# Wavelet-gated token mixing, windowed attention and an MLP over sixteen images

A Trainium2 kernel in raw Bass, and a series of changes to it. Each change is traced through the code, then its result is given.

The kernel runs as a software pipeline of slots: every engine walks the same slot numbers, `OFF` and `TOFF` say in which slot a stage of an image or of an image pair falls, and `run_slots` unrolls the first and last slots around a loop. The GpSimd engine does most of the wavelet work, the tensor engine does projections, scores, attention and MLP products, and the vector and scalar engines empty PSUM and do the softmax and most normalization steps. Two weight groups are scaled and split into high and low fp16 parts: `weights_max`, a sum on the tensor engine into `w_sum_ps`, `weights_scale`, then the split. The two banks of `ps_g` are shared by ten stages, and `wait_bank` looks back along `GENERAL` for the last product in a bank and waits until it has been read. Semaphores that count per image, head or pair order most of the rest.

## The inputs

The reference program's inputs, by name, type and shape:

~~~text
x: float32 [16, 256, 256, 1]
L0_tok_Wa: float32 [1024, 1]
L0_tok_ba: float32 [1]
L0_tok_Wd1: float32 [3072, 3]
L0_tok_bd1: float32 [3]
L0_tok_Wd2: float32 [12288, 3]
L0_tok_bd2: float32 [3]
L0_tok_Wd3: float32 [49152, 3]
L0_tok_bd3: float32 [3]
L0_attn_Wq: float32 [256, 256]
L0_attn_bq: float32 [256]
L0_attn_Wk: float32 [256, 256]
L0_attn_bk: float32 [256]
L0_attn_Wv: float32 [256, 256]
L0_attn_bv: float32 [256]
L0_ffn_w1: float32 [1024, 256]
L0_ffn_b1: float32 [1024]
L0_ffn_w2: float32 [256, 1024]
L0_ffn_b2: float32 [256]
~~~

## The kernel

This version passes the check below. Parts that the changes do not touch are left out, as marked.

~~~python
from contextlib import ExitStack
import concourse.bass as bass
from concourse import mybir
ALU = mybir.AluOpType
ACT = mybir.ActivationFunctionType
AX_X = mybir.AxisListType.X
F32 = mybir.dt.float32
BF16 = mybir.dt.bfloat16
FP16 = mybir.dt.float16
FP8 = mybir.dt.float8e4
I32 = mybir.dt.int32
P = 128
IMAGES = 16
PAIRS = IMAGES // 2
TOK = 256
E = 256
HEADS = 16
HD = E // HEADS
W = 64
HID = 4 * E
EPS = 1e-5
BIG = 3.0e38
PARTS = ((0, 0), (0, 1), (0, 2), (1, 0), (1, 1), (2, 0))
KROWS = HD * len(PARTS)
VW = HD + 1
XC = 8 * 128
D1, D2, D3, DA = 0, 768, 960, 1008
OFF = dict(load_h=-6, ln1_stats=-4, ln1_rstd=-3, ln1_norm=-2, n1_hi=-2, n1_lo=-1, tr1=0, qt=1, q_rest=3, q_mid=4,
           q_low=5, put_q=6, kt=3, k_rest=5, k_mid=6, k_low=7, put_k=8, get0=8, get1=12, sa=12, v=12, v_again=13, max0=16, mt0=18,
           max1=20, mt1=22, load_res=22, sb=20, pv=21, ae0=25, ae1=29, res=30, ln2_stats=31, ln2_rstd=32, ln2_norm=33,
           n2_hi=34, n2_lo=35, tr2=36, up0=37, up1=38, up2=39, up3=40, down=42, out_add=45, store=46)
TOFF = dict(x_load=-28, wave_cols=-23, wave_rows=-22, wave_2=-21, wave_3=-20, dot0=-21, dot1=-21, dot2=-18, dots_2=-18,
            dots_3=-17, sums=-17, logits=-16, expo=-15, gates=-15, scale_deep=-14, scale_1=-13, merge_3=-13, merge_2=-12,
            merge_lo=-11, merge_hi=-10, merge_even=-9, merge_odd=-8, h_store=-7)
FIRST_SLOT = min(TOFF.values())
FIRST_ROUND, LAST_ROUND = 3, 6
LAST_SLOT = 8 * (IMAGES - 1) + max(OFF.values())
W_GROUPS = (dict(max=-8, sum=-7, scale=-7, split=-6, matrices=(0, 3)),
            dict(max=20, sum=22, scale=22, split=24, matrices=(3, 4)))
WARM_UP = {20: 12}
W2_SLOT = 27
GENERAL = ((0, 0, "up3", 0), (0, 1, "tr1", 1), (1, 1, "qt", 0), (2, 0, "down", 1), (3, 0, "kt", 0), (4, 0, "tr2", 1),
           (4, 1, "v", 0), (5, 0, "up0", 1), (6, 0, "up1", 0), (7, 0, "up2", 1))
BANK = {name: bank for _, _, name, bank in GENERAL}
HI_LO = ((0, 0), (0, 1), (1, 0))
N_SCALE = 2.0 ** 11
W_TOP = 2.0 ** 14
W_LEAST = 2.0 ** -100
class Image:
    def __init__(self, r, c):
        self.r, self.c = r, c
        self.par = c % 2
        self.static = isinstance(r, int)
    def count(self, per, add=0):
        k = per * self.c + add
        return k if self.static else self.r * (2 * per) + k
    def half(self, per, add=0):
        k = per * (self.c // 2) + add
        return k if self.static else self.r * per + k
    def past(self, n):
        return not self.static or self.c >= n
    def back(self, n):
        return Image(self.r, self.c - n)
class Slot:
    def __init__(self, r, s):
        self.r, self.s = r, s
        self.static = isinstance(r, int)
    def image(self, off):
        c, rest = divmod(self.s - off, 8)
        if rest or (self.static and not 0 <= c < IMAGES):
            return None
        return Image(self.r, c)
    def stage(self, name):
        return self.image(OFF[name])
    def heads(self, name):
        for j in range(8):
            i = self.image(OFF[name] + j)
            if i is not None:
                yield i, j
    def pair(self, name):
        k, rest = divmod(self.s - TOFF[name], 16)
        if rest or (self.static and not 0 <= k < PAIRS):
            return None
        return Pair(self.r, k)
class Pair:
    def __init__(self, r, k):
        self.r, self.k = r, k
        self.static = isinstance(r, int)
    def count(self, per, add=0):
        k = per * self.k + add
        return k if self.static else self.r * per + k
    def index(self):
        return self.k if self.static else self.r + self.k
    def past(self, n):
        return not self.static or self.k >= n
def run_slots(engine, body):
    for s in range(FIRST_SLOT, 16 * FIRST_ROUND):
        body(Slot(0, s))
    with engine.Fori(FIRST_ROUND, LAST_ROUND) as r:
        for s in range(16):
            body(Slot(r, s))
    for s in range(16 * LAST_ROUND, LAST_SLOT + 1):
        body(Slot(0, s))
def build(nc, x, wqkv, w1, w2, wtok, small, rows, consts, bf16_ones, out):
    h_dram = nc.dram_tensor("h_dram", [IMAGES, TOK, E], F32, kind="Internal").ap()
    qk_dram = nc.dram_tensor("qk_dram", [2, 2, 3, E, TOK], BF16, kind="Internal").ap()
    with ExitStack() as ctx:
        def sb(name, shape, dt=F32):
            return ctx.enter_context(nc.sbuf_tensor(name, shape, dt))
        def ps(name, shape):
            return ctx.enter_context(nc.psum_tensor(name, shape, F32))
        def sem(name):
            return ctx.enter_context(nc.semaphore(name))
# ... lines 114 to 151 left out
        logit_max = sb("logit_max", [P, 3])
        expo = sb("expo", [P, 10])
        gate_den = sb("gate_den", [P, 4])
        gate = sb("gate", [P, 10])
        apx3 = det[:, DA:DA + 16].rearrange("p (a b) -> p a b", a=1)
        def bands(at, rows_):
            n = rows_ * 16 * rows_
            return [det[:, at + b * n:at + (b + 1) * n].rearrange("p (a b) -> p a b", a=rows_) for b in range(3)]
        det1, det2, det3 = bands(D1, 4), bands(D2, 2), bands(D3, 1)
        h1 = sb("h1", [P, 2, 2, E])
        stats = sb("stats", [P, 2, 6])
# ... lines 163 to 177 left out
        probs = sb("probs", [P, 4, 320])
        den = sb("den", [P, 2, 8])
        rden = sb("rden", [P, 2, 8])
        att = sb("att", [P, 2, E])
        res = sb("res", [P, 2, 2, E])
        h2 = sb("h2", [P, 2, 2, E])
        stats2 = sb("stats2", [P, 2, 6])
        mean_var2 = sb("mean_var2", [P, 2, 2])
        var_eps2 = sb("var_eps2", [P, 2])
        rstd2 = sb("rstd2", [P, 2])
        n2 = sb("n2", [P, 2, E])
        n2_16 = sb("n2_16", [P, 2, 2, E], FP16)
        n2t = sb("n2t", [P, 2, 2, TOK], FP16)
        hid_q = sb("hid_q", [P, HID // P, TOK], FP8)
        mlp_q = sb("mlp_q", [P, 2, E], FP16)
        final = sb("final", [P, 2, E])
        ps_a = ps("ps_a", [P, 2, 512])
        ps_b = ps("ps_b", [P, 2, 512])
        ps_o = ps("ps_o", [P, 2, 512])
        ps_g = ps("ps_g", [P, 2, 512])
        row_ps = [ps_o[:, g, 384:512].bitcast(BF16)[0:8, :] for g in range(2)]
        w_sum_ps = ps_g[:, BANK["up1"], 0:4]
        sums_ps = ps_g[:, BANK["up3"], 0:10]
        w_in = sem("w_in")
        tok_w_in = sem("tok_w_in")
        const_in = sem("const_in")
        x_in = sem("x_in")
        h_stored = sem("h_stored")
        h1_in = [sem(f"h1_in{k}") for k in range(2)]
        res_in = [sem(f"res_in{k}") for k in range(2)]
        qk_put = [sem(f"qk_put{k}") for k in range(2)]
        qk_got = [[sem(f"qk_got{g}{k}") for k in range(2)] for g in range(2)]
        row_in = [[sem(f"row_in{g}{k}") for k in range(2)] for g in range(2)]
        stored = sem("stored")
        S = {n: sem(n) for n in (
            "vals_set", "w_ready", "w_abs_in", "w_sum_done", "w_scale_in", "w_hi", "w_lo",
            "cols_split", "waved", "waved_deep", "dotted", "sums_done", "logits_in", "logits_ok", "expo_done", "scaled", "scaled_deep", "merged",
            "stats1", "rstd1_ready", "n1_ready", "tr1_done", "n1t_ready", "qt_done", "kt_done",
            "q_full", "k_full", "q_high", "k_high", "n1_hi", "n1_lo", "n2_hi", "n2_lo", "scale1", "scale2", "q_rest", "k_rest", "q_mid", "k_mid", "q_low", "k_low",
            "v_done", "vals_in", "vals_ready", "sa_done", "max_done", "neg_max_ready", "mt_done", "row_ready", "ghost_ready",
            "sb_done", "exp_done", "pv_done", "att_half", "h2_ready", "stats2_ready", "rstd2_ready", "n2_ready",
            "tr2_done", "n2t_ready", "up_done", "relu_done", "down_done", "mlp_ready", "final_ready", "pool_step", "eps1", "eps2")}
        emptied = {"tr1": ("n1t_ready", 1, 0), "qt": ("q_full", 1, 0), "kt": ("k_full", 1, 0), "v": ("vals_in", 1, 0),
                   "tr2": ("n2t_ready", 1, 0),
                   "up0": ("relu_done", 4, 0), "up1": ("relu_done", 4, 1), "up2": ("relu_done", 4, 2),
                   "up3": ("relu_done", 4, 3), "down": ("mlp_ready", 1, 0)}
        def wait_bank(pe, slot, stage):
            bank = BANK[stage]
            order = [(s, n) for s, _, n, b in GENERAL if b == bank]
            at = [n for _, n in order].index(stage)
            for back in range(1, 60):
                turn, k = divmod(at - back, len(order))
                s8, name = order[k]
                when = slot.s - slot.s % 8 + 8 * turn + s8
                if slot.static and not 0 <= (when - OFF[name]) // 8 < IMAGES:
                    continue
                sem_name, per, add = emptied[name]
                pe.wait_ge(S[sem_name], Slot(slot.r, when).stage(name).count(per, add + 1))
                return
        def wait_all(engine, *waits):
            ready = [(semaphore, value if isinstance(value, int) else engine.to_reg(value)) for semaphore, value in waits]
            for semaphore, value in ready:
                engine.wait_ge(semaphore, value)
        def wavelet(engine, TT, slot, mine):
            def split_rows(lo, hi, dets, apx):
                TT(apx, lo[:, 0::2, :], lo[:, 1::2, :], ALU.add)
                TT(dets[0], lo[:, 0::2, :], lo[:, 1::2, :], ALU.subtract)
                TT(dets[1], hi[:, 0::2, :], hi[:, 1::2, :], ALU.add)
                return TT(dets[2], hi[:, 0::2, :], hi[:, 1::2, :], ALU.subtract)
            def split_cols(src, lo, hi):
                TT(lo, src[:, :, 0::2], src[:, :, 1::2], ALU.add)
                return TT(hi, src[:, :, 0::2], src[:, :, 1::2], ALU.subtract)
            def merge_rows(a, b, dst):
                TT(dst[:, 0::2, :], a, b, ALU.add)
                TT(dst[:, 1::2, :], a, b, ALU.subtract)
            def merge_cols(lo, hi, dst, op, odd):
                TT(dst[:, :, odd::2], lo, hi, op)
# ... lines 255 to 275 left out
            if (p := slot.pair("merge_3")) is not None and mine(p):
                engine.wait_ge(S["scaled_deep"], p.count(1, 1))
                merge_rows(apx3, det3[0], lo3)
                merge_rows(det3[1], det3[2], hi3)
# ... lines 280 to 290 left out
            if (p := slot.pair("merge_lo")) is not None and mine(p):
                engine.wait_ge(S["scaled"], p.count(1, 1))
                merge_rows(apx1[:], det1[0], low)
            if (p := slot.pair("merge_hi")) is not None and mine(p):
# ... lines 295 to 303 left out
        with nc.Block() as block:
            @block.sync
            def _(sp):
                def load_tokens(dst, image, semaphore):
                    src = h_dram[image.c if image.static else image.r * 2 + image.c]
                    sp.dma_start(dst, src.rearrange("(b p) e -> p b e", p=P)).then_inc(semaphore, 16)
                def weights():
                    sp.dma_start(wtok_sb[:], wtok).then_inc(tok_w_in, 16)
                    sp.dma_start(consts_sb[:], consts).then_inc(const_in, 16)
                    sp.dma_start(small_sb[:], small).then_inc(w_in, 16)
                    sp.dma_start(rows_sb[:], rows).then_inc(const_in, 16)
                    sp.dma_start(wqkv_sb[:], wqkv).then_inc(w_in, 16)
                    for k in range(2):
                        sp.dma_start(stack[1][KROWS:KROWS + 1, k].rearrange("p h t -> p (h t)").bitcast(F32),
                                     bf16_ones[k:k + 1, :]).then_inc(w_in, 16)
                    sp.dma_start(w1_sb[:], w1).then_inc(w_in, 16)
                    sp.dma_start(w2_raw[:], w2).then_inc(w_in, 16)
# ... lines 321 to 377 left out
            def _(pool):
# ... lines 379 to 381 left out
                pool.drain()
                def inverse_std(mv, ve, rs, chain, chain2, i, done):
                    nc.gpsimd.tensor_tensor(ve[:], mv[:, :, 1], eps[:], ALU.add).then_inc(chain, 1)
                    pool.wait_ge(chain, i.count(1, 1))
                    nc.gpsimd.tensor_tensor(ve[:], ve[:], minus_half[:], ALU.pow).then_inc(chain2, 1)
                    pool.wait_ge(chain2, i.count(1, 1))
                    nc.gpsimd.tensor_tensor(rs[:], ve[:], n_scale[:], ALU.mult).then_inc(done, 1)
                def body(slot):
                    if (i := slot.stage("ln1_rstd")) is not None:
# ... lines 391 to 408 left out
                    if (i := slot.stage("res")) is not None:
                        pool.wait_ge(S["att_half"], i.count(2, 2))
                        pool.wait_ge(res_in[i.par], i.half(16, 16))
                        if i.past(2):
                            pool.wait_ge(S["final_ready"], i.count(1, -1))
                        nc.gpsimd.tensor_tensor(h2[:, i.par], att[:], res[:, i.par], ALU.add).then_inc(S["h2_ready"], 1)
                    if (i := slot.stage("out_add")) is not None:
                        pool.wait_ge(S["mlp_ready"], i.count(1, 1))
                        if i.past(1):
                            pool.wait_ge(stored, i.count(16))
                        nc.gpsimd.tensor_tensor(final[:], mlp_q[:], h2[:, i.par], ALU.add).then_inc(S["final_ready"], 1)
                    wavelet(pool, nc.gpsimd.tensor_tensor, slot, lambda p: not (p.static and p.k == 0))
                run_slots(pool, body)
            @block.scalar
            def _(act):
                def body(slot):
                    def wait_up():
                        for n in range(4):
                            if (i := slot.stage(f"up{n}")) is not None:
                                act.wait_ge(S["up_done"], i.count(4, n + 1))
                                if n == 0 and i.past(1):
                                    act.wait_ge(S["down_done"], i.count(1))
                    if (p := slot.pair("expo")) is not None:
                        act.wait_ge(S["logits_ok"], p.count(1, 1))
                        nc.scalar.activation(expo[:], logit[:], ACT.Exp).then_inc(S["expo_done"], 1)
                    def row_out(g):
                        if (i := slot.stage(f"mt{g}")) is not None:
                            act.wait_ge(S["mt_done"], i.count(2, g + 1))
                            if i.past(1):
                                act.wait_ge(row_in[g][1 - i.par], i.back(1).half(16, 16))
                            nc.scalar.activation(neg_max_row[:, g, :], row_ps[g], ACT.Copy).then_inc(S["row_ready"], 1)
# ... lines 440 to 454 left out
                    def exponential(k):
                        for i, j in slot.heads("sb"):
                            h = 2 * j + k
                            act.wait_ge(S["sb_done"], i.count(HEADS, h + 1))
                            if i.past(1) or h >= 4:
                                act.wait_ge(S["pv_done"], i.count(HEADS, h - 3))
                            nc.scalar.activation(probs[:, h % 4, :], ps_b[:, h % 2, 0:320], ACT.Exp).then_inc(S["exp_done"], 1)
# ... lines 462 to 508 left out
                    for n, group in enumerate(W_GROUPS):
                        if slot.static and slot.s == group["split"]:
                            act.wait_ge(S["w_scale_in"], n + 1)
                            for m in range(*group["matrices"]):
                                whole, split = (wqkv_sb[:, m], wqkv_16[:, 0, m]) if m < 3 else (w1_sb[:], w1_16[:, 0])
# ... lines 514 to 517 left out
            def _(dve):
                V = nc.vector
                def weights_max(n, m0, m1):
                    if n == 0:
                        dve.wait_ge(w_in, 96)
                        V.memset(w_abs[:], 0.0)
                        V.memset(ones[:], 1.0)
                        V.tensor_copy(ident_bf[:], ident)
                        V.tensor_copy(ident_16[:], ident)
                        dve.drain()
                    flat = wqkv_sb[:].rearrange("p m k e -> p m (k e)") if n == 0 else w1_sb[:].rearrange("p k e -> p (k e)")
                    V.tensor_reduce(w_abs[:, m0:m1], flat, AX_X, ALU.max, apply_absolute_value=True)
                    dve.drain().then_inc(S["w_abs_in"], 1)
                def weights_scale(n, m0, m1):
# ... lines 532 to 541 left out
                    if n == 0:
                        V.tensor_scalar(w_scale[:, 4:5], w_scale[:, 4:5], float(HD) ** -0.5, None, ALU.mult)
                        V.tensor_scalar(bq, bq, float(HD) ** -0.5, None, ALU.mult)
                    dve.drain().then_inc(S["w_scale_in"], 1)
                def weights_lo(n, m0, m1):
                    dve.wait_ge(S["w_hi"], n + 1)
                    for m in range(m0, m1):
                        whole, hi, lo = ((wqkv_sb[:, m], wqkv_16[:, 0, m], wqkv_16[:, 1, m]) if m < 3 else
                                         (w1_sb[:], w1_16[:, 0], w1_16[:, 1]))
                        V.scalar_tensor_tensor(out=lo, in0=whole, scalar=w_scale[:, m:m + 1], in1=hi,
                                               op0=ALU.mult, op1=ALU.subtract)
                    dve.drain().then_inc(S["w_ready"], 1)
                def second_weights():
                    V.tensor_copy(w2_q[:], w2_raw[:], saturate=False)
                    V.tensor_copy(b2_q[:], b2)
                    dve.drain().then_inc(S["w_ready"], 1)
# ... lines 558 to 565 left out
                def body(slot):
                    wavelet(dve, V.tensor_tensor, slot, lambda p: p.static and p.k == 0)
                    def maximum(k):
                        for i, j in slot.heads("sa"):
                            h = 2 * j + k
                            dve.wait_ge(S["sa_done"], i.count(HEADS, h + 1))
                            V.tensor_reduce(maxes[:, i.par, :, h], ps_a[:, h % 2, 0:384].rearrange("p (b k) -> p b k", b=2),
                                            AX_X, ALU.max).then_inc(S["max_done"], 1)
                    maximum(0)
                    if (i := slot.stage("ln1_stats")) is not None:
# ... lines 576 to 622 left out
                    if (p := slot.pair("gates")) is not None:
                        dve.wait_ge(S["expo_done"], p.count(1, 1))
                        e3 = expo[:, 0:9].rearrange("p (l o) -> p l o", l=3)
                        V.tensor_reduce(gate_den[:, 0:3], e3, AX_X, ALU.add)
# ... lines 627 to 636 left out
                    for name, levels, done in (("scale_deep", ((1, det2), (2, det3)), "scaled_deep"),
                                               ("scale_1", ((0, det1),), "scaled")):
                        if (p := slot.pair(name)) is not None:
# ... lines 640 to 642 left out
                            if name == "scale_deep":
                                V.tensor_scalar(apx3, apx3, gate[:, 9:10], None, ALU.mult)
                            dve.drain().then_inc(S[done], 1)
                    for g in range(2):
                        if (i := slot.stage(f"max{g}")) is not None:
                            hs = slice(8 * g, 8 * g + 8)
                            dve.wait_ge(S["max_done"], i.count(HEADS, 8 * g + 8))
                            if g == 0 and i.past(2):
                                dve.wait_ge(S["mt_done"], i.count(2, -2))
                            for b in range(2):
                                V.tensor_scalar(neg_max[:, i.par, b, hs], maxes[:, i.par, b, hs], floor[:, b:b + 1], -1.0,
                                                ALU.max, ALU.mult)
                            dve.drain()
                            V.tensor_scalar(ghost_in[:, i.par, :, hs], neg_max[:, i.par, :, hs], 0.0, None,
                                            ALU.min).then_inc(S["neg_max_ready"], 1)
                    for g in range(2):
                        if (i := slot.stage(f"ae{g}")) is not None:
                            dve.wait_ge(S["pv_done"], i.count(HEADS, 8 * g + 8))
                            dve.wait_ge(S["ghost_ready"], i.count(1, 1))
                            if g == 0 and i.past(1):
                                dve.wait_ge(S["h2_ready"], i.count(1))
                            o = ps_o[:, g, 0:8 * 2 * VW].rearrange("p (h b d) -> p b h d", h=8, b=2)
                            for b in range(2):
                                V.scalar_tensor_tensor(out=den[:, b, :], in0=ghost[:, i.par, b, 8 * g:8 * g + 8],
                                                       scalar=phantoms[:, b:b + 1], in1=o[:, b, :, HD], op0=ALU.mult, op1=ALU.add)
                            dve.drain()
                            V.reciprocal(rden[:], den[:])
                            dve.drain()
                            for b in range(2):
                                last = V.tensor_tensor(att[:, b, g * P:(g + 1) * P].rearrange("p (h d) -> p h d", d=HD),
                                                       o[:, b, :, 0:HD],
                                                       rden[:, b, :].unsqueeze(2).to_broadcast([P, 8, HD]), ALU.mult)
                            last.then_inc(S["att_half"], 1)
                    if (i := slot.stage("ln2_stats")) is not None:
                        dve.wait_ge(S["h2_ready"], i.count(1, 1))
                        for b in range(2):
                            V.bn_stats(stats2[:, b], h2[:, i.par, b, :])
                        dve.drain()
                        V.bn_aggr(mean_var2[:, 0], stats2[:, 0])
                        V.bn_aggr(mean_var2[:, 1], stats2[:, 1]).then_inc(S["stats2_ready"], 1)
                    if (i := slot.stage("ln2_norm")) is not None:
                        dve.wait_ge(S["rstd2_ready"], i.count(1, 1))
                        if i.past(1):
                            dve.wait_ge(S["n2_lo"], i.count(1))
                        for b in range(2):
                            last = V.tensor_scalar(n2[:, b], h2[:, i.par, b, :], mean_var2[:, b, 0:1], rstd2[:, b:b + 1],
                                                   ALU.subtract, ALU.mult)
                        last.then_inc(S["n2_ready"], 1)
                    if (i := slot.stage("down")) is not None:
                        dve.wait_ge(S["down_done"], i.count(1, 1))
                        if i.past(1):
                            dve.wait_ge(S["final_ready"], i.count(1))
                        for b in range(2):
                            last = V.tensor_tensor(mlp_q[:, b], ps_g[:, BANK["down"], b * E:(b + 1) * E], b2_q[:], ALU.add)
                        last.then_inc(S["mlp_ready"], 1)
                    maximum(1)
                    for t, name in enumerate("qk"):
                        if (i := slot.stage(f"{name}_rest")) is not None:
                            dve.wait_ge(S[f"{name}_high"], i.count(1, 1))
                            V.tensor_tensor(rest[t][:], rest[t][:], parts[t][:, 0], ALU.subtract).then_inc(S[f"{name}_rest"], 1)
                    if (i := slot.stage("v")) is not None:
                        dve.wait_ge(S["v_done"], i.count(1, 1))
                        if i.past(2):
                            dve.wait_ge(S["pv_done"], i.count(HEADS, -HEADS))
                        for b in range(2):
                            last = V.scalar_tensor_tensor(
                                out=vals[:, i.par, :, b * VW:b * VW + HD],
                                in0=ps_g[:, BANK["v"], b * E:(b + 1) * E].rearrange("p (h d) -> p h d", d=HD),
                                scalar=w_scale[:, 6:7], in1=bv.rearrange("p (h d) -> p h d", d=HD), op0=ALU.mult, op1=ALU.add)
                        last.then_inc(S["vals_in"], 1)
                    if (p := slot.pair("sums")) is not None:
                        dve.wait_ge(S["sums_done"], p.count(1, 1))
                        if p.static and p.k == 0:
                            dve.wait_ge(const_in, 32)
                        V.tensor_tensor(logit[:], sums_ps, logit_scale, ALU.mult).then_inc(S["logits_in"], 1)
                    if slot.static:
                        for n, group in enumerate(W_GROUPS):
                            for when, step in (("max", weights_max), ("scale", weights_scale), ("split", weights_lo)):
                                if slot.s == group[when]:
                                    step(n, *group["matrices"])
                        if slot.s == W2_SLOT:
                            second_weights()
                run_slots(dve, body)
            @block.tensor
            def _(pe):
                mm = nc.tensor.matmul
                def general(stage):
                    return ps_g[:, BANK[stage], :]
                def transposes(src, dst):
                    dst = dst.bitcast(FP16).rearrange("p (s e b t) -> p s e b t", s=2, e=2, b=2)
                    for part in range(2):
                        for e in range(2):
                            for b in range(2):
                                last = nc.tensor.transpose(dst[:, part, e, b, :], src[:, part, b, e * P:(e + 1) * P], ident_16[:])
                    return last
                def product(dst, weights, tokens):
                    for n, (a, b) in enumerate(HI_LO):
                        for k in range(2):
                            last = mm(dst, weights(a, k), tokens(b, k), start=(n + k == 0), stop=(n == len(HI_LO) - 1 and k == 1))
                    return last
                def scores_by_query(i, h):
                    q, k, dst = stack[0][0:KROWS, i.par, h, :], stack[1][0:KROWS, i.par, h, :], ps_a[:, h % 2, :]
                    mm(dst[:, 0:128], q[:, 0:128], k[:, 0:128], start=True, stop=True)
                    mm(dst[W:P, 128:192], q[:, 64:128], k[:, 128:192], start=True, stop=True)
                    mm(dst[:, 192:320], q[:, 128:256], k[:, 128:256], start=True, stop=True)
                    mm(dst[W:P, 320:384], q[:, 192:256], k[:, 64:128], start=True, stop=True).then_inc(S["sa_done"], 1)
                def scores_by_key(i, h):
                    q, k, dst = stack[0][:, i.par, h, :], stack[1][:, i.par, h, :], ps_b[:, h % 2, :]
                    mm(dst[:, 0:128], k[:, 0:128], q[:, 0:128], start=True, stop=True)
                    mm(dst[:, 128:256], k[:, 128:256], q[:, 128:256], start=True, stop=True)
                    mm(dst[0:W, 256:320], k[:, 128:192], q[:, 64:128], start=True, stop=True)
                    mm(dst[W:P, 256:320], k[:, 64:128], q[:, 192:256], start=True, stop=True).then_inc(S["sb_done"], 1)
                def attend(i, h):
                    pr, v = probs[:, h % 4, :], vals[:, i.par, h, :]
                    dst = ps_o[:, h // 8, (h % 8) * 2 * VW:(h % 8 + 1) * 2 * VW]
                    mm(dst[:, 0:VW], pr[:, 0:128], v[:, 0:VW], start=(h % 8 == 0), stop=False, skip_group_check=True)
                    mm(dst[:, VW:2 * VW], pr[:, 128:256], v[:, VW:2 * VW], start=False, stop=False, skip_group_check=True)
                    mm(dst[W:P, :], pr[:, 256:320], v[:, 2 * VW:4 * VW], start=False, stop=True,
                       skip_group_check=True).then_inc(S["pv_done"], 1)
                def body(slot):
                    if slot.static and slot.s in WARM_UP:
                        for n in range(WARM_UP[slot.s]):
                            mm(ps_b[:, 1, :], ident_16[:], wqkv_16[:, 0, n % 3].rearrange("p k e -> p (k e)"), start=True, stop=True)
                    for n, group in enumerate(W_GROUPS):
                        if slot.static and slot.s == group["sum"]:
                            pe.wait_ge(S["w_abs_in"], n + 1)
                            if n == 1:
                                wait_bank(pe, slot, "up1")
                            mm(w_sum_ps, ones[:], w_abs[:], start=True, stop=True).then_inc(S["w_sum_done"], 1)
                        if slot.static and slot.s == group["split"] + 1:
                            pe.wait_ge(S["w_scale_in"], n + 1)
                    def heads(j8):
                        for i, j in slot.heads("sb"):
                            h = 2 * j + j8
                            if h % 8 == 0:
                                pe.wait_ge(row_in[h // 8][i.par], i.half(16, 16))
                            if i.past(1) or h >= 2:
                                pe.wait_ge(S["exp_done"], i.count(HEADS, h - 1))
                            if not i.past(2) and h == 0:
                                pe.wait_ge(w_in, 96)
                            scores_by_key(i, h)
                        for i, j in slot.heads("sa"):
                            h = 2 * j + j8
                            if h % 8 == 0:
                                pe.wait_ge(qk_got[h // 8][i.par], i.half(96, 96))
                            if i.past(1) or h >= 2:
                                pe.wait_ge(S["max_done"], i.count(HEADS, h - 1))
                            else:
                                pe.wait_ge(S["vals_set"], 1)
                            scores_by_query(i, h)
                        for i, j in slot.heads("pv"):
                            h = 2 * j + j8
                            if h == 0:
                                pe.wait_ge(S["vals_ready"], i.count(1, 1))
                            if h % 8 == 0:
                                pe.wait_ge(S["row_ready"], i.count(2, h // 8 + 1))
                            pe.wait_ge(S["exp_done"], i.count(HEADS, h + 1))
                            attend(i, h)
                    def wait_down():
                        if (i := slot.stage("down")) is not None:
                            pe.wait_ge(S["relu_done"], i.count(4, 4))
                            wait_bank(pe, slot, "down")
                    wait_down()
                    heads(0)
                    for g in range(2):
                        if (i := slot.stage(f"mt{g}")) is not None:
                            pe.wait_ge(S["neg_max_ready"], i.count(2, g + 1))
                            if i.past(1):
                                pe.wait_ge(S["att_half"], i.count(2, g - 1))
                            for b in range(2):
                                last = nc.tensor.transpose(row_ps[g][:, b * P:(b + 1) * P],
                                                           neg_max[:, i.par, b, 8 * g:8 * g + 8], ident_bf[:])
                            last.then_inc(S["mt_done"], 1)
                    if (p := Slot(slot.r, slot.s - 1).pair("sums")) is not None:
                        pe.wait_ge(S["logits_in"], p.count(1, 1))
                    stages = [(place, name) for s8, place, name, _ in GENERAL if (slot.s - s8) % 8 == 0]
                    if stages[0][0] == 1:
                        heads(1)
                    for n, (place, name) in enumerate(stages):
                        if n == 1:
                            heads(1)
                        i = slot.stage(name)
                        if i is None:
                            continue
                        g = general(name)
                        if name == "tr1":
                            pe.wait_ge(S["n1_lo"], i.count(1, 1))
                            wait_bank(pe, slot, name)
                            if not i.past(1):
                                pe.wait_ge(S["w_ready"], 1)
                            transposes(n1_16, g).then_inc(S["tr1_done"], 1)
                        elif name in ("qt", "kt"):
                            t = "qk".index(name[0])
                            pe.wait_ge(S["n1t_ready"], i.count(1, 1))
                            wait_bank(pe, slot, name)
                            for e in range(2):
                                dst = g[:, e * TOK:(e + 1) * TOK]
                                if t == 0:
                                    def tokens(part, k):
                                        return n1t[:, i.par, part, k, 0:TOK]
                                else:
                                    dst = dst.rearrange("p (b t) -> p b t", b=2)
                                    def tokens(part, k):
                                        return n1t[:, i.par, part, k, :].rearrange("p (a t) -> p a t", a=2)[:, :, 0:P]
                                last = product(dst, lambda part, k: wqkv_16[:, part, t, k, e * P:(e + 1) * P], tokens)
                            last.then_inc(S[f"{name}_done"], 1)
                        elif name == "v":
                            wait_bank(pe, slot, name)
                            for b, at in ((0, 0), (1, 3 * W)):
                                last = product(g[:, b * E:(b + 1) * E], lambda part, k: n1t[:, i.par, part, k, at:at + P],
                                               lambda part, k: wqkv_16[:, part, 2, k, :])
                            last.then_inc(S["v_done"], 1)
                        elif name == "tr2":
# ... lines 856 to 859 left out
                            transposes(n2_16, g).then_inc(S["tr2_done"], 1)
                        elif name in ("up0", "up1", "up2", "up3"):
                            n = int(name[2])
                            pe.wait_ge(S["n2t_ready"], i.count(1, 1))
# ... lines 864 to 877 left out
                    if (p := slot.pair("sums")) is not None:
                        if p.static and p.k == 0:
                            pe.wait_ge(const_in, 32)
                        pe.wait_ge(S["dotted"], p.count(1, 1))
                        wait_bank(pe, Slot(slot.r, slot.s + 1), "up3")
                        mm(sums_ps, same_image, dots[:], start=True, stop=True).then_inc(S["sums_done"], 1)
                run_slots(pe, body)
def kernel(x, L0_tok_Wa, L0_tok_ba, L0_tok_Wd1, L0_tok_bd1, L0_tok_Wd2, L0_tok_bd2, L0_tok_Wd3, L0_tok_bd3,
# ... lines 886 to 890 left out
    def a(v):
        return np.asarray(v)
    strips = np.concatenate([np.arange(0, 16), np.arange(24, 32), np.arange(16, 24)])
    pixels = a(x).reshape(PAIRS, 2, 32, 8, 2, P)[:, :, strips].transpose(0, 1, 4, 2, 3, 5).reshape(PAIRS, P, XC)
    def band_weights(wd, rows_):
        w = a(wd).reshape(3, 32, rows_, 2, 16 * rows_, 3)[:, strips].transpose(5, 3, 1, 0, 2, 4)
        return w.reshape(3, 64, 3 * 16 * rows_ * rows_)
# ... lines 898 to 902 left out
    def k_major(w):
        return a(w).T.reshape(-1, P, w.shape[0]).transpose(1, 0, 2)
    def by_partition(v):
        return a(v).reshape(-1, P).T
    def on_all(v):
        return np.broadcast_to(a(v)[None], (P, v.shape[0]))
    def feature_major(w):
        return a(w).reshape(2, 8, HD, -1).transpose(0, 2, 1, 3).reshape(a(w).shape)
# ... lines 911 to 927 left out
    aps = {k: nc.dram_tensor(k, v.shape, mybir.dt.from_np(v.dtype), kind="ExternalInput").ap() for k, v in host.items()}
    out = nc.dram_tensor("out", [IMAGES, P, 2, E], F32, kind="ExternalOutput").ap()
# ... lines 930 to 934 left out
~~~

## The check

Each version is built for the chip and then run in the instruction-level simulator with its race detector on. The run must end, and the outputs must be finite and agree with the reference within bounds. A version can fail by a data race (a PSUM bank conflict among them), a semaphore race, a deadlock, NaN or inf, wrong values, a read of memory that it has not written, or a refusal by the build. The simulator fills memory that was never written with NaN and refuses most reads of bytes that still belong to an earlier tile.

## Change 1, to the kernel above

This one passes the check and is taken as given; some later changes start from it.

~~~diff
--- before.py
+++ after.py
@@ -196,7 +196,7 @@
         ps_o = ps("ps_o", [P, 2, 512])
         ps_g = ps("ps_g", [P, 2, 512])
         row_ps = [ps_o[:, g, 384:512].bitcast(BF16)[0:8, :] for g in range(2)]
-        w_sum_ps = ps_g[:, BANK["up1"], 0:4]
+        w_sum_ps = ps_g[:, BANK["up3"], 0:4]
         sums_ps = ps_g[:, BANK["up3"], 0:10]
         w_in = sem("w_in")
         tok_w_in = sem("tok_w_in")
@@ -769,8 +769,6 @@
                             if n == 1:
                                 wait_bank(pe, slot, "up1")
                             mm(w_sum_ps, ones[:], w_abs[:], start=True, stop=True).then_inc(S["w_sum_done"], 1)
-                        if slot.static and slot.s == group["split"] + 1:
-                            pe.wait_ge(S["w_scale_in"], n + 1)
                     def heads(j8):
                         for i, j in slot.heads("sb"):
                             h = 2 * j + j8
~~~

## Change 2, to the kernel above

~~~diff
--- before.py
+++ after.py
@@ -36,9 +36,9 @@
 FIRST_ROUND, LAST_ROUND = 3, 6
 LAST_SLOT = 8 * (IMAGES - 1) + max(OFF.values())
 W_GROUPS = (dict(max=-8, sum=-7, scale=-7, split=-6, matrices=(0, 3)),
-            dict(max=20, sum=22, scale=22, split=24, matrices=(3, 4)))
-WARM_UP = {20: 12}
-W2_SLOT = 27
+            dict(max=22, sum=24, scale=24, split=26, matrices=(3, 4)))
+WARM_UP = {21: 12}
+W2_SLOT = 30
 GENERAL = ((0, 0, "up3", 0), (0, 1, "tr1", 1), (1, 1, "qt", 0), (2, 0, "down", 1), (3, 0, "kt", 0), (4, 0, "tr2", 1),
            (4, 1, "v", 0), (5, 0, "up0", 1), (6, 0, "up1", 0), (7, 0, "up2", 1))
 BANK = {name: bank for _, _, name, bank in GENERAL}
@@ -769,8 +769,6 @@
                             if n == 1:
                                 wait_bank(pe, slot, "up1")
                             mm(w_sum_ps, ones[:], w_abs[:], start=True, stop=True).then_inc(S["w_sum_done"], 1)
-                        if slot.static and slot.s == group["split"] + 1:
-                            pe.wait_ge(S["w_scale_in"], n + 1)
                     def heads(j8):
                         for i, j in slot.heads("sb"):
                             h = 2 * j + j8
@@ -813,6 +811,9 @@
                                 last = nc.tensor.transpose(row_ps[g][:, b * P:(b + 1) * P],
                                                            neg_max[:, i.par, b, 8 * g:8 * g + 8], ident_bf[:])
                             last.then_inc(S["mt_done"], 1)
+                    for n, group in enumerate(W_GROUPS):
+                        if slot.static and slot.s == group["scale"] + 1:
+                            pe.wait_ge(S["w_scale_in"], n + 1)
                     if (p := Slot(slot.r, slot.s - 1).pair("sums")) is not None:
                         pe.wait_ge(S["logits_in"], p.count(1, 1))
                     stages = [(place, name) for s8, place, name, _ in GENERAL if (slot.s - s8) % 8 == 0]
~~~

The second weight group, the warm-up products and `W2_SLOT` move to later slots, and the tensor engine's `w_scale_in` wait moves to after the row transposes, one slot past the scale. Two things are to be checked: whether `wait_bank(pe, slot, "up1")` in slot 24 asks only for a `vals_in` count that issued products can yield, and whether `ps_b[:, 1, :]` holds no unread scores at the warm-up in slot 21.

The second sum now stands in slot 24, so `slot.s - slot.s % 8` is 24. For "up1" one step back is v with turn 0: 24 + 4 = 28, image 2, and the wait asks for `vals_in` 3. The tensor queue has issued `v` only in slots 12 and 20. The third `v` stands in slot 28, behind this wait, and the vector engine counts `vals_in` only after `v_done` 3. The tensor engine would stop here for good.

That stop lies three slots behind another fault. In slot 20 `heads(1)` writes the scores of head 1 into `ps_b[:, 1, :]` and brings `sb_done` to 2. The scalar engine reads `ps_b[:, h % 2, 0:320]` for head 1 once `sb_done` is 2. The warm-up opens slot 21 with twelve products into the same bank. The first waits on `exp_done` in the tensor queue are in `heads(0)` of slot 21, behind the warm-up. Nothing orders the products against the read: they share a bank and all partitions, and the scores can be overwritten before they are read. This is met first, since the read needs only slot 20.

Verdict: it fails with a data race.

Result: the version failed with a data race.

~~~text
PsumBankConflict: PSUM bank conflict (core 0): Activation READ(ps_b) and the earlier PE WRITE(ps_b) both use PSUM bank 3, partitions 0-31, and nothing orders them: the earlier instruction is PE instruction #209 and engine Activation is only synchronized with PE instructions through #190. Two engines may not access one 2048-byte PSUM bank within the same 32-partition quadrant at the same time, reads included and whether or not their bytes overlap (here partitions 0-127 on PE and 0-127 on Activation): the bank is one single-ported RAM per partition and the hardware does not arbitrate. On trn2 the NEFF runs to completion and NRT reports TRAINIUM_NC_ERROR_TYPE_PSUM_COLLISION (NRT_EXEC_COMPLETED_WITH_ERR, code 1004), a colliding read can return corrupted data and a colliding Activation or DVE write is mostly dropped; measured for every pairing of a PE write, an Activation read or write and a DVE read or write in one block, clean across quadrants and across banks. Order the two with a semaphore wait, or put them on different banks. (neuron-cc's scheduler fences such pairs, in a pass concourse does not run; Tile serializes the accesses to each PSUM bank.)
[cut]
~~~

## Change 3, on top of change 1

~~~diff
--- before.py
+++ after.py
@@ -36,9 +36,9 @@
 FIRST_ROUND, LAST_ROUND = 3, 6
 LAST_SLOT = 8 * (IMAGES - 1) + max(OFF.values())
 W_GROUPS = (dict(max=-8, sum=-7, scale=-7, split=-6, matrices=(0, 3)),
-            dict(max=20, sum=22, scale=22, split=24, matrices=(3, 4)))
+            dict(max=22, sum=24, scale=24, split=26, matrices=(3, 4)))
 WARM_UP = {20: 12}
-W2_SLOT = 27
+W2_SLOT = 30
 GENERAL = ((0, 0, "up3", 0), (0, 1, "tr1", 1), (1, 1, "qt", 0), (2, 0, "down", 1), (3, 0, "kt", 0), (4, 0, "tr2", 1),
            (4, 1, "v", 0), (5, 0, "up0", 1), (6, 0, "up1", 0), (7, 0, "up2", 1))
 BANK = {name: bank for _, _, name, bank in GENERAL}
@@ -767,7 +767,7 @@
                         if slot.static and slot.s == group["sum"]:
                             pe.wait_ge(S["w_abs_in"], n + 1)
                             if n == 1:
-                                wait_bank(pe, slot, "up1")
+                                wait_bank(pe, slot, "up3")
                             mm(w_sum_ps, ones[:], w_abs[:], start=True, stop=True).then_inc(S["w_sum_done"], 1)
                     def heads(j8):
                         for i, j in slot.heads("sb"):
@@ -811,6 +811,9 @@
                                 last = nc.tensor.transpose(row_ps[g][:, b * P:(b + 1) * P],
                                                            neg_max[:, i.par, b, 8 * g:8 * g + 8], ident_bf[:])
                             last.then_inc(S["mt_done"], 1)
+                    for n, group in enumerate(W_GROUPS):
+                        if slot.static and slot.s == group["scale"] + 1:
+                            pe.wait_ge(S["w_scale_in"], n + 1)
                     if (p := Slot(slot.r, slot.s - 1).pair("sums")) is not None:
                         pe.wait_ge(S["logits_in"], p.count(1, 1))
                     stages = [(place, name) for s8, place, name, _ in GENERAL if (slot.s - s8) % 8 == 0]
~~~

The second weight group and `W2_SLOT` move later, its sum's bank wait names "up3", and the tensor engine waits on `w_scale_in` one slot after each scale. Two things are to be checked: whether `wait_bank(pe, slot, "up3")` in slot 24 finds the last product written to that bank of `ps_g`, and whether the `w_scale_in` wait can be met and precedes the `qt` product of slot 25.

In slot 24 the search for "up3" starts at index 0 of up3, qt, kt, v, up1. One step back is up1 at 22, image -2, skipped. The next is v at 20, image 1, so the wait asks for `vals_in` 2. After slot 20 no product enters bank 0 until the sum: up1 in slot 22 and up3 in slot 24 have image -2, and `sums` falls in slots 15 and 31. The wait names the last product in the bank.

`weights_scale` runs at the end of vector slot 24 and gives `w_scale_in` 2 with a drain. The sum it needs is issued at the head of tensor slot 24, and `maximum` in that vector slot needs heads 8 and 9 of image 1, also issued in tensor slot 24. The wait `pe.wait_ge(S["w_scale_in"], n + 1)` stands in slot 25, so these products are ahead of it. It precedes the loop over `stages`, which issues `qt`. For the first group the same wait falls in slot -6, after the sum of slot -7. Both counts are reached and `qt` follows the read.

Verdict: it passes the check.

Result: the version passed the check.

## Change 4, on top of change 3

~~~diff
--- before.py
+++ after.py
@@ -37,7 +37,7 @@
 LAST_SLOT = 8 * (IMAGES - 1) + max(OFF.values())
 W_GROUPS = (dict(max=-8, sum=-7, scale=-7, split=-6, matrices=(0, 3)),
             dict(max=22, sum=24, scale=24, split=26, matrices=(3, 4)))
-WARM_UP = {20: 12}
+WARM_UP = {19: 12, 20: 8}
 W2_SLOT = 30
 GENERAL = ((0, 0, "up3", 0), (0, 1, "tr1", 1), (1, 1, "qt", 0), (2, 0, "down", 1), (3, 0, "kt", 0), (4, 0, "tr2", 1),
            (4, 1, "v", 0), (5, 0, "up0", 1), (6, 0, "up1", 0), (7, 0, "up2", 1))
~~~

The warm-up now issues twelve products in slot 19 and eight in slot 20, instead of twelve in slot 20 alone. Two things are to be checked: whether `ps_b[:, 1, :]` holds no scores still to be read by `exponential` when these products write it, and whether `ident_16` and `wqkv_16` are fully written before the first product of slot 19 reads them.

`exponential` and `scores_by_key` both follow `slot.heads("sb")`, and `sb` has offset 20. The first scores in `ps_b[:, 1, :]` are those of head 1, image 0, issued by `heads(1)` in slot 20. The warm-up stands at the head of the tensor body, so twelve products in slot 19 and eight in slot 20 all come earlier in the queue. The TensorE page of the Trainium skill says that matmuls start and complete in program order. The scalar engine reads this half only after `sb_done` 2, the last product of head 1, and those products use `start=True`. No scores are pending when the warm-up writes.

The vector engine fills `ident_16` in slot -8 inside `weights_max`. `weights_lo` in slot -6 waits for `w_hi` 1 and ends in `dve.drain().then_inc(S["w_ready"], 1)`. The tensor engine waits for `w_ready` 1 at `tr1` of image 0 in slot 0. Under that wait `qt`, `kt` and `v` already read all three matrices of `wqkv_16` in slots 1, 3 and 12. The second group's split writes `w1_16` only, so slot 19 reads finished weights.

Verdict: it passes the check.

Result: the version passed the check.

## Change 5, on top of change 3

~~~diff
--- before.py
+++ after.py
@@ -37,7 +37,7 @@
 LAST_SLOT = 8 * (IMAGES - 1) + max(OFF.values())
 W_GROUPS = (dict(max=-8, sum=-7, scale=-7, split=-6, matrices=(0, 3)),
             dict(max=22, sum=24, scale=24, split=26, matrices=(3, 4)))
-WARM_UP = {20: 12}
+WARM_UP = {19: 12, 20: 8}
 W2_SLOT = 30
 GENERAL = ((0, 0, "up3", 0), (0, 1, "tr1", 1), (1, 1, "qt", 0), (2, 0, "down", 1), (3, 0, "kt", 0), (4, 0, "tr2", 1),
            (4, 1, "v", 0), (5, 0, "up0", 1), (6, 0, "up1", 0), (7, 0, "up2", 1))
@@ -811,9 +811,6 @@
                                 last = nc.tensor.transpose(row_ps[g][:, b * P:(b + 1) * P],
                                                            neg_max[:, i.par, b, 8 * g:8 * g + 8], ident_bf[:])
                             last.then_inc(S["mt_done"], 1)
-                    for n, group in enumerate(W_GROUPS):
-                        if slot.static and slot.s == group["scale"] + 1:
-                            pe.wait_ge(S["w_scale_in"], n + 1)
                     if (p := Slot(slot.r, slot.s - 1).pair("sums")) is not None:
                         pe.wait_ge(S["logits_in"], p.count(1, 1))
                     stages = [(place, name) for s8, place, name, _ in GENERAL if (slot.s - s8) % 8 == 0]
~~~

The warm-up becomes twelve products in slot 19 and eight in slot 20, and the tensor engine's wait on `w_scale_in` one slot after each scale is removed. Two things are to be checked: whether `ps_b[:, 1, :]` holds no unread scores when the warm-up writes it, and whether the `qt` product of slot 25 is still ordered after `weights_scale` has read `w_sum_ps` in slot 24.

`sb` has offset 20, so head 1 of image 0, in `heads(1)` of slot 20, is the first to put scores in `ps_b[:, 1, :]`. The warm-up opens the body, so its twelve products in slot 19 and eight in slot 20 precede those scores in the tensor queue. The scalar engine reads that half only after `sb_done` 2. No unread scores are there.

The sum of slot 24 lies in bank 0 of `ps_g`, and `weights_scale` reads it in the steps that close the vector body of slot 24. `qt` of image 3 writes bank 0 in slot 25. Its bank search skips up3 at 24 and up1 at 22 and asks for `vals_in` 2, the `v` of slot 20. `n1t_ready` 4 belongs to `tr1`, a slot-24 stage. The heads of slot 25 wait for `max_done` 25 and 26, given by `maximum(0)` and `maximum(1)` in vector slot 24, ahead of `weights_scale`. `exp_done` comes from the scalar engine, which meets `w_scale_in` 2 only in slot 26. No wait covers the read, so `qt` writes the bank unordered against it.

Verdict: it fails with a data race.

Result: the version failed with a data race.

~~~text
PsumBankConflict: PSUM bank conflict (core 0): PE WRITE(ps_g) and the earlier DVE READ(ps_g) both use PSUM bank 6, partitions 0-31, and nothing orders them: the earlier instruction is DVE instruction #251 and engine PE is only synchronized with DVE instructions through #250. Two engines may not access one 2048-byte PSUM bank within the same 32-partition quadrant at the same time, reads included and whether or not their bytes overlap (here partitions 0-127 on DVE and 0-127 on PE): the bank is one single-ported RAM per partition and the hardware does not arbitrate. On trn2 the NEFF runs to completion and NRT reports TRAINIUM_NC_ERROR_TYPE_PSUM_COLLISION (NRT_EXEC_COMPLETED_WITH_ERR, code 1004), a colliding read can return corrupted data and a colliding Activation or DVE write is mostly dropped; measured for every pairing of a PE write, an Activation read or write and a DVE read or write in one block, clean across quadrants and across banks. Order the two with a semaphore wait, or put them on different banks. (neuron-cc's scheduler fences such pairs, in a pass concourse does not run; Tile serializes the accesses to each PSUM bank.)
[cut]
~~~

## Change 6, on top of change 1

~~~diff
--- before.py
+++ after.py
@@ -696,6 +696,29 @@
                             last = V.tensor_tensor(mlp_q[:, b], ps_g[:, BANK["down"], b * E:(b + 1) * E], b2_q[:], ALU.add)
                         last.then_inc(S["mlp_ready"], 1)
                     maximum(1)
+                    if (p := slot.pair("gates")) is not None:
+                        dve.wait_ge(S["expo_done"], p.count(1, 1))
+                        e3 = expo[:, 0:9].rearrange("p (l o) -> p l o", l=3)
+                        V.tensor_reduce(gate_den[:, 0:3], e3, AX_X, ALU.add)
+                        V.tensor_scalar(gate_den[:, 3:4], expo[:, 9:10], 1.0, None, ALU.add)
+                        dve.drain()
+                        V.reciprocal(gate_den[:], gate_den[:])
+                        dve.drain()
+                        V.tensor_tensor(gate[:, 0:9].rearrange("p (l o) -> p l o", l=3), e3,
+                                        gate_den[:, 0:3].unsqueeze(2).to_broadcast([P, 3, 3]), ALU.mult)
+                        V.tensor_copy(gate[:, 9:10], gate_den[:, 3:4])
+                        dve.drain()
+                        V.tensor_tensor(gate[:], gate[:], gate_scale, ALU.mult)
+                        dve.drain()
+                    for name, levels, done in (("scale_deep", ((1, det2), (2, det3)), "scaled_deep"),
+                                               ("scale_1", ((0, det1),), "scaled")):
+                        if (p := slot.pair(name)) is not None:
+                            for l, dets in levels:
+                                for b in range(3):
+                                    V.tensor_scalar(dets[b], dets[b], gate[:, 3 * l + b:3 * l + b + 1], None, ALU.mult)
+                            if name == "scale_deep":
+                                V.tensor_scalar(apx3, apx3, gate[:, 9:10], None, ALU.mult)
+                            dve.drain().then_inc(S[done], 1)
                     for t, name in enumerate("qk"):
                         if (i := slot.stage(f"{name}_rest")) is not None:
                             dve.wait_ge(S[f"{name}_high"], i.count(1, 1))
@@ -740,6 +763,9 @@
                         for k in range(2):
                             last = mm(dst, weights(a, k), tokens(b, k), start=(n + k == 0), stop=(n == len(HI_LO) - 1 and k == 1))
                     return last
+                def idle_products(dst, many):
+                    for _ in range(many):
+                        mm(dst, ident_16[:], wqkv_16[:, 0, 0].rearrange("p k e -> p (k e)"), start=True, stop=True)
                 def scores_by_query(i, h):
                     q, k, dst = stack[0][0:KROWS, i.par, h, :], stack[1][0:KROWS, i.par, h, :], ps_a[:, h % 2, :]
                     mm(dst[:, 0:128], q[:, 0:128], k[:, 0:128], start=True, stop=True)
@@ -811,6 +837,9 @@
                                 last = nc.tensor.transpose(row_ps[g][:, b * P:(b + 1) * P],
                                                            neg_max[:, i.par, b, 8 * g:8 * g + 8], ident_bf[:])
                             last.then_inc(S["mt_done"], 1)
+                    for n, group in enumerate(W_GROUPS):
+                        if slot.static and slot.s == group["scale"] + 1:
+                            pe.wait_ge(S["w_scale_in"], n + 1)
                     if (p := Slot(slot.r, slot.s - 1).pair("sums")) is not None:
                         pe.wait_ge(S["logits_in"], p.count(1, 1))
                     stages = [(place, name) for s8, place, name, _ in GENERAL if (slot.s - s8) % 8 == 0]
~~~

The vector engine's body gains blocks for `gates`, `scale_deep` and `scale_1` after `maximum(1)`; the tensor engine gains a helper `idle_products` and a `w_scale_in` wait one slot after each scale. Two things are to be checked: whether `det1`, `det2`, `det3` and `apx3` are multiplied by `gate` exactly once per pair, and whether `scaled_deep` and `scaled` rise by the one per pair that the merges count.

The kernel's own `gates`, `scale_deep` and `scale_1` blocks stay in the vector body above the `max` stages; the diff adds a second set behind `maximum(1)`. Both test the same `slot.pair(name)`, so each pair passes through both. `det1`, `det2`, `det3` and `apx3` are multiplied by `gate` twice, which gives wrong values.

Each set ends in `dve.drain().then_inc(S[done], 1)`, so a pair adds two. Pair 0 has `scale_deep` in slot -14 and leaves `scaled_deep` at 2. Pair 1 belongs to the GpSimd engine by `lambda p: not (p.static and p.k == 0)`. Its `merge_3`, in slot 3, waits with `engine.wait_ge(S["scaled_deep"], p.count(1, 1))` for 2, a count that pair 0 alone has filled. The vector engine scales pair 1 in slot 2, and this wait no longer holds the merges back until then. The GpSimd engine can read `det` first, and the multiplications that follow, `det2` leading, write `det` with no order against those reads. This is met when the vector engine runs its slot 2, long before any output is compared.

Verdict: it fails with a data race.

Result: the version failed with a data race.

~~~text
RaceCondition: Single-core race (core 0)
WRITE(det) without proper synchronization with prior op READ(det) which is Pool instruction #38, but this WRITE is only synchronized with Pool instructions through #30.
Prior Instruction I-665 :  PL TensorTensor out=[dt.float32@low_set+64:[[512, 128], [128, 2], [1, 32]]] in=[dt.float32@apx2_set:[[64, 128], [1, 64]], dt.float32@det_set+768:[[1024, 128], [1, 64]]] op=AluOpType.subtract 
Current Instruction I-2859 : DVE TensorScalarPtr out=[dt.float32@det_set+768:[[1024, 128], [1, 64]]] in=[dt.float32@det_set+768:[[1024, 128], [1, 64]], dt.float32@gate_set+3:[[10, 128], [1, 1]]] op0=AluOpType.mult reverse0=False op1=AluOpType.bypass reverse1=False apply_transpose=False is_tensor_scalar_addr=False is_scalar_tensor_tensor=False is_tensor_tensor_scan=False negate_second_output=False 
~~~
